# A change to a kernel

A Trainium2 kernel in raw Bass. Each change is traced through the code before it is run; then its result is given, and at the end why.

## The inputs

From the reference program:

~~~python
kernel_name = 'mk_lm_tower_d1_tok_ids1024_r4_df337a'
~~~

The reference program's inputs, by name, type and shape:

~~~text
x: int32 [8, 512]
L0_tok_weight: float32 [8000, 256]
L0_attn_w_aq: float32 [256, 8, 128]
L0_attn_w_ak: float32 [256, 8, 128]
L0_attn_w_av: float32 [256, 8, 128]
L0_attn_w_ao: float32 [8, 128, 256]
L0_ffn_Wr: float32 [256, 8]
L0_ffn_W1: float32 [8, 256, 1024]
L0_ffn_b1: float32 [8, 1024]
L0_ffn_W2: float32 [8, 1024, 256]
L0_ffn_b2: float32 [8, 256]
~~~

## The kernel

This version passes the check below. Parts that the changes do not touch are left out, as marked.

~~~python
import concourse.bass as bass
from concourse import mybir
from concourse.alu_op_type import AluOpType as ALU
from contextlib import ExitStack
F32 = mybir.dt.float32
F32R = mybir.dt.float32r
BF16 = mybir.dt.bfloat16
I32 = mybir.dt.int32
ACT = mybir.ActivationFunctionType
AX = mybir.AxisListType
P = 128
B, T, M = 8, 512, 256
H, D = 8, 128
VOCAB = 8000
N = B * T
TB = T // P
KT = M // P
NB = N // P
E, DI, TOPK = 8, 1024, 1024
EPS = 1e-5
ROWS = [(3, 0, 0, 0), (2, 1, 0, 512), (0, 1, 384, 896), (1, 0, 0, 1024)]
P_COL = {ib: col for ib, _, _, col in ROWS}
ROW_AT = {ib: k for k, (ib, _, _, _) in enumerate(ROWS)}
P_COLS = sum((ib + 1) * P for ib in range(TB))
PT_COL = {0: 0, 1: 512, 2: 896, 3: 1152}
T_FILLS = [([(2, 2), (2, 3), (3, 3)], 896), ([(0, 0), (0, 1), (0, 2), (0, 3)], 0),
           ([(1, 1), (1, 2), (1, 3)], 512)]
V_SLOT = {0: [0, 1], 1: [2], 2: [3], 3: [4], 4: [5], 5: [6], 6: [7], 7: []}
def build_attention(nc, a, ident, h2, x2, wr, shared):
    ctx = ExitStack()
    with ctx:
        def sb(name, shape, dt=F32):
            return ctx.enter_context(nc.sbuf_tensor(name, shape, dt))
        def sem(name):
            return ctx.enter_context(nc.semaphore(name))
# ... lines 36 to 47 left out
        mean_var = sb("mean_var", [P, TB, 2])
# ... lines 49 to 52 left out
        xT = [sb(f"xT_{p}", [P, KT, T], F32R) for p in ("hi", "lo")]
        q_cos, q_sin = sb("q_cos", [P, T]), sb("q_sin", [P, T])
        k_cos, k_sin = sb("k_cos", [P, T]), sb("k_sin", [P, T])
        qT = [sb(f"qT_{p}", [P, 2, T], F32R) for p in ("hi", "lo")]
        kT = [sb(f"kT_{p}", [P, 2, T], F32R) for p in ("hi", "lo")]
        v = [sb(f"v_{p}", [P, 2 * TB, 4 * D], F32R) for p in ("hi", "lo")]
        prob = sb("prob", [P, 2, P_COLS])
        mask_f = prob[:, 0, 0:P]
        row_min = sb("row_min", [P, 2, TB])
        row_sum = sb("row_sum", [P, 2, TB])
        row_inv = sb("row_inv", [P, 2, TB])
        pT = [sb(f"pT_{p}", [P, P_COLS], F32R) for p in ("hi", "lo")]
        oT = [sb(f"oT_{p}", [P, T], F32R) for p in ("hi", "lo")]
        bank = [ctx.enter_context(nc.psum_tensor(f"bank{i}", [P, 512], F32)) for i in range(8)]
        proj_ps, s_ps, r_ps = bank[0:2], bank[2:4], bank[6:8]
        o_ps, t_ps = bank[4], [bank[5], bank[4], bank[5]]
        names = """wq_in wk_in wv_in wo_in tables_in w_hi w_lo consts
            ids_in emb_in res_in stats_done aggr_done var_eps rstd_done xn_ready xt_tr xt_hi xt_lo
            q_proj k_proj v_proj q_rope k_rope q_add k_add q_hi k_hi q_lo k_lo v_hi v_lo
            s_done s_min exp_done inv_done norm_done t_done t_hi t_lo o_done o_hi o_lo
            out_done r_evac
            stats2_done aggr2_done var2_eps rstd2_done apart""".split()
        s = {n: sem(n) for n in names} | shared
        block = ctx.enter_context(nc.Block())
        def after(eng, name, count):
            if isinstance(count, int) and count <= 0:
                return
            eng.wait_ge(s[name], count)
        def alone(eng):
            eng.sem_inc(s["apart"], 1)
        def batches(eng, body):
            body(0, range(8), lambda h: h >= 0)
            with eng.Fori(1, B - 1) as b:
                body(b, range(8), lambda h: True)
            body(B - 1, range(11), lambda h: h < H)
        wsrc = {k: a[f"w{k}"].rearrange("(t p) n -> p t n", p=P) for k in "qkv"}
        wraw = {k: x2[:, 8 * i:8 * i + 8, :].rearrange("p (t g) m -> p t (g m)", t=KT)
                for i, k in enumerate("qkv")}
        wraw_o = x2[:, 24:32, :]
        out_b = a["out"].rearrange("(b p) m -> p b m", p=P)
        rows_b = a["rows"].rearrange("(b p) m -> p b m", p=P)
        @block.sync
        def _(sp):
            sp.dma_start(ids[:], a["ids"][0]).then_inc(s["ids_in"], 16)
            sp.dma_start(ident[:], a["ident"][:, :]).then_inc(s["tables_in"], 16)
            sp.dma_start(mask_f, a["mask"][:, :]).then_inc(s["tables_in"], 16)
            sp.dma_start(rope_k[:], a["rope"][:, :, :]).then_inc(s["tables_in"], 16)
            for k in "qkv":
                if k == "v":
                    sp.wait_ge(s["emb_in"], 16 * TB)
                sp.dma_start(wraw[k], wsrc[k]).then_inc(s[f"w{k}_in"], 16)
            sp.dma_start(wraw_o, a["wo"].rearrange("h d m -> d h m")).then_inc(s["wo_in"], 16)
            sp.dma_start(wr[:], a["wr"].rearrange("(t p) e -> p t e", p=P))\
                .then_inc(s["wr_in"], 16)
            def store_h2(b):
                after(sp, "r_evac", b + 1)
                sp.dma_start(out_b[:, bass.ds(b * TB, TB), :], h2[:]).then_inc(s["h2_out"], 16)
            def store_x2(b):
                after(sp, "x2_ready", TB * (b + 1))
                sp.dma_start(rows_b[:, bass.ds(b * TB, TB), 0:M], x2[:, bass.ds(b * TB, TB), :])\
                    .then_inc(s["x2_out"], 16)
            def body(b, slots, ok):
                if not (isinstance(b, int) and b == 0):
                    store_h2(b - 1)
                after(sp, "r_evac", b)
                after(sp, "emb_in", (b + 1) * 16 * TB)
                sp.dma_start(emb_res[:], emb[:]).then_inc(s["res_in"], 16)
                if len(slots) == H:
                    sp.dma_start(ids[:], a["ids"][b + 1]).then_inc(s["ids_in"], 16)
                if not (isinstance(b, int) and b == 0):
                    store_x2(b - 1)
            batches(sp, body)
            store_h2(B - 1)
        @block.gpsimd
        def _(pool):
            nc.gpsimd.memset(neg_half[:], -0.5).then_inc(s["consts"], 1)
            def gather(b, blocks):
                after(pool, "ids_in", (b + 1) * 16)
                after(pool, "res_in", b * 16)
# ... lines 132 to 174 left out
            def body(b, slots, ok):
                for h in slots:
                    n = b * H + h
                    live = ok(h) and h < H
                    if live:
                        add(b, h, "q")
                    if ok(h - 2):
                        after(pool, "inv_done", 2 * (n - 2) + 2)
                        norm(b, h - 2, [3])
                    if live:
                        low(b, h, "q")
                        add(b, h, "k")
                        low(b, h, "k")
                    if len(slots) == H and h in (3, 4, 5):
                        gather(b + 1, [h - 3])
                    if len(slots) == H and h == 6:
                        rsqrt(b + 1)
                    if ok(h - 1):
                        after(pool, "inv_done", 2 * (n - 1) + 1)
                        norm(b, h - 1, [0, 1, 2])
                    if len(slots) == H and h == 5:
                        gather(b + 1, [3])
                    if h == 4 and not (isinstance(b, int) and b == 0):
                        rsqrt2(b - 1)
            batches(pool, body)
        @block.scalar
        def _(act):
            def hi_of(out, in_, name):
                nc.scalar.activation(out, in_, ACT.Copy).then_inc(s[name], 1)
# ... lines 204 to 208 left out
            def xt(b):
                for kt in range(KT):
                    after(act, "xt_tr", KT * b + kt + 1)
                    hi_of(xT[0][:, kt, :], proj_ps[kt][:], "xt_hi")
            def exp(b, h, k):
                n = b * H + h
                ib, bk, pc, col = ROWS[k]
                w = (ib + 1) * P
                after(act, "s_min", TB * n + (1, 3, 3, 4)[k])
                after(act, "t_done", 3 * (n - 2) + 3)
                nc.scalar.activation(prob[:, h % 2, col:col + w], s_ps[bk][:, pc:pc + w], ACT.Exp,
                                     bias=row_min[:, h % 2, k:k + 1], scale=-1.0,
                                     accum_out=row_sum[:, h % 2, k:k + 1]).then_inc(s["exp_done"], 1)
# ... lines 222 to 236 left out
                after(act, "v_proj", 2 * TB * b + t + 1)
                after(act, "o_done", (b - 1) * H + 4 * (t // TB) + 4)
                hi_of(v[0][:, t, :], proj_ps[i][:], "v_hi")
            for k in "qk":
                act.wait_ge(s[f"w{k}_in"], 16)
                hi_of(w_qkv[k][0][:], wraw[k], "w_hi")
            xt(0)
# ... lines 244 to 275 left out
                        t_high(b, h - 2, 2)
                    if ok(h - 1):
                        exp(b, h - 1, 3)
            batches(act, body)
        @block.vector
        def _(dve):
            def low_of(out, in_, hi, name):
                nc.vector.tensor_tensor(out, in_, hi.bitcast(F32), ALU.subtract)\
                    .then_inc(s[name], 1)
            def stats_of(b, blocks):
                after(dve, "emb_in", (b + 1) * 16 * TB)
                for tb in blocks:
# ... lines 288 to 345 left out
            def aggregate2(b):
                after(dve, "stats2_done", 2 * b + 2)
                alone(dve)
                for tb in range(TB):
                    last = nc.vector.bn_aggr(mean_var2[:, tb, :], stats2[:, tb, :])
                last.then_inc(s["aggr2_done"], 1)
            def normalise2(b, blocks):
                after(dve, "rstd2_done", b + 1)
                if isinstance(b, int) and b == 0:
                    dve.wait_ge(s["w_lo"], 4)
                for tb in blocks:
                    nc.vector.tensor_scalar(
                        x2[:, bass.ds(b * TB + tb, 1), :].rearrange("p o m -> p (o m)"),
                        h2[:, tb, :], mean_var2[:, tb, 0:1], rstd2[:, tb:tb + 1],
                        ALU.subtract, ALU.mult).then_inc(s["x2_ready"], 1)
            def layernorm2(b, h, half):
                if isinstance(b, int) and b == 0 or h >= H:
# ... lines 363 to 435 left out
        def _(pe):
            PARTS = [(0, 0), (0, 1), (1, 0)]
# ... lines 438 to 451 left out
            def project(b, h, x):
                n = b * H + h
                ps = proj_ps[0 if x == "q" else 1]
                if h == 0:
                    after(pe, "xt_lo", KT * (b + 1))
                elif x == "q":
                    after(pe, "v_lo", 2 * TB * b + V_SLOT[h - 1][-1] + 1)
                elif h == 1:
                    after(pe, "v_lo", 2 * TB * b + 2)
                else:
                    after(pe, "k_rope", n)
                products(ps[:], [([w[:, kt, h * D:(h + 1) * D] for w in w_qkv[x]],
                                  [t[:, kt, :] for t in xT]) for kt in range(KT)])\
                    .then_inc(s[f"{x}_proj"], 1)
            def values(b, h, i):
# ... lines 467 to 521 left out
                                    stop=hh == H - 1 and ib % 2 == 1)
                if half:
                    last.then_inc(s["out_done"], 1)
            pe.wait_ge(s["tables_in"], 48)
            xt(0)
            def body(b, slots, ok):
                for h in slots:
                    n = b * H + h
                    live = ok(h) and h < H
                    if live:
                        if isinstance(b, int) and b == 0 and h == 0:
                            pe.wait_ge(s["w_lo"], 1)
                        project(b, h, "q")
                        if isinstance(b, int) and b == 0 and h == 0:
# ... lines 536 to 565 left out
                        scores(b, h - 1, [3])
                    if ok(h - 2):
                        turn(b, h - 2, 2)
            batches(pe, body)
LIST_A = 32
CH = TOPK // P
HALF = 512
DT = DI // P
ROW = M + E
def build_router(nc, a, ident, h2, x2, wr, score, score_rows, shared):
    ctx = ExitStack()
    with ctx:
        def sb(name, shape, dt=F32):
            return ctx.enter_context(nc.sbuf_tensor(name, shape, dt))
        NG = NB // TB
        xT = sb("r_xT", [P, 2, KT, TB * P])
        lT = sb("r_lT", [E, 2, TB * P])
        top = sb("r_top", [P, NB])
        total = sb("r_total", [P, NB])
        logit = sb("r_logit", [P, NB, E])
        stats, mean_var = sb("r_stats", [P, TB, 6]), sb("r_mean_var", [P, TB, 2])
        rstd, neg_half = sb("r_rstd", [P, TB]), sb("r_neg_half", [P, TB])
        x_ps = [[ctx.enter_context(nc.psum_tensor(f"rx{i}{kt}", [P, TB * P], F32))
                 for kt in range(KT)] for i in range(2)]
        lT_ps = [ctx.enter_context(nc.psum_tensor(f"r_lT_ps{i}", [E, TB * P], F32))
                 for i in range(2)]
        l_ps = ctx.enter_context(nc.psum_tensor("r_logits", [P, NB, E], F32))
        names = "r_tr r_copy0 r_copy1 r_logitsT r_lT r_logits_done r_step r_exp r_score r_const r_aggr r_eps r_rstd".split()
        s = {n: ctx.enter_context(nc.semaphore(n)) for n in names} | shared
        block = ctx.enter_context(nc.Block())
        @block.sync
        def _(sp):
            sp.wait_ge(s["x2_ready"], NB)
            sp.dma_start(a["rows"].rearrange("(b p) m -> p b m", p=P)[:, NB - TB:NB, 0:M],
                         x2[:, NB - TB:NB, :]).then_inc(s["x2_out"], 16)
            sp.wait_ge(s["r_score"], 1)
            sp.dma_start(a["rows"].rearrange("(b p) m -> p b m", p=P)[:, :, M:ROW],
                         score_rows[:]).then_inc(s["score_out"], 16)
            sp.wait_ge(s["h2_out"], 16 * B)
            sp.wait_ge(s["x2_out"], 16 * B)
        @block.gpsimd
        def _(pool):
            nc.gpsimd.memset(neg_half[:], -0.5).then_inc(s["r_const"], 1)
            pool.wait_ge(s["r_const"], 1)
            pool.wait_ge(s["r_aggr"], 1)
            nc.gpsimd.tensor_scalar(rstd[:], mean_var[:, :, 1], EPS, None, ALU.add)\
                .then_inc(s["r_eps"], 1)
            pool.wait_ge(s["r_eps"], 1)
            nc.gpsimd.tensor_tensor(rstd[:], rstd[:], neg_half[:], ALU.pow)\
                .then_inc(s["r_rstd"], 1)
        @block.vector
        def _(dve):
            step = [0]
            def chained(ins):
                step[0] += 1
                ins.then_inc(s["r_step"], 1)
                dve.wait_ge(s["r_step"], step[0])
            def copy_half(g):
                dve.wait_ge(s["r_tr"], 2 * g + 2)
                if g >= 2:
                    dve.wait_ge(s["r_logitsT"], g - 1)
                nc.vector.tensor_copy(xT[:, g % 2, 1, :], x_ps[g % 2][1][:])\
                    .then_inc(s["r_copy1"], 1)
            for tb in range(TB):
                last = nc.vector.bn_stats(stats[:, tb, :], h2[:, tb, :])
            chained(last)
            for tb in range(TB):
                last = nc.vector.bn_aggr(mean_var[:, tb, :], stats[:, tb, :])
            last.then_inc(s["r_aggr"], 1)
            for g in range(2):
                copy_half(g)
            dve.wait_ge(s["r_rstd"], 1)
            for tb in range(TB):
                nc.vector.tensor_scalar(x2[:, NB - TB + tb, :], h2[:, tb, :], mean_var[:, tb, 0:1],
                                        rstd[:, tb:tb + 1], ALU.subtract, ALU.mult)\
                    .then_inc(s["x2_ready"], 1)
            for g in range(2, NG):
                copy_half(g)
            dve.wait_ge(s["r_logits_done"], NG)
            chained(nc.vector.tensor_reduce(top[:], l_ps[:], AX.X, ALU.max))
            nc.vector.tensor_tensor(logit[:], l_ps[:], top[:].unsqueeze(2).to_broadcast([P, NB, E]),
                                    ALU.subtract).then_inc(s["r_exp"], 1)
            dve.wait_ge(s["r_exp"], 2)
            chained(nc.vector.tensor_reduce(total[:], logit[:], AX.X, ALU.add))
            chained(nc.vector.reciprocal(total[:], total[:]))
            nc.vector.tensor_tensor(score_rows[:], logit[:],
                                    total[:].unsqueeze(2).to_broadcast([P, NB, E]), ALU.mult)\
                .then_inc(s["r_score"], 1)
            nc.vector.tensor_tensor(score[:].rearrange("p e b -> p b e"), logit[:],
                                    total[:].unsqueeze(2).to_broadcast([P, NB, E]), ALU.mult)\
                .then_inc(s["r_score"], 1)
        @block.scalar
        def _(act):
            for g in range(NG + 1):
                if g < NG:
                    act.wait_ge(s["r_tr"], 2 * g + 1)
                    if g >= 2:
                        act.wait_ge(s["r_logitsT"], g - 1)
                    nc.scalar.activation(xT[:, g % 2, 0, :], x_ps[g % 2][0][:], ACT.Copy)\
                        .then_inc(s["r_copy0"], 1)
                if g >= 1:
                    u = g - 1
                    act.wait_ge(s["r_logitsT"], u + 1)
                    if u >= 2:
                        act.wait_ge(s["r_logits_done"], u - 1)
                    nc.scalar.activation(lT[:, u % 2, :], lT_ps[u % 2][:], ACT.Copy)\
                        .then_inc(s["r_lT"], 1)
            act.wait_ge(s["r_exp"], 1)
            nc.scalar.activation(logit[:], logit[:], ACT.Exp).then_inc(s["r_exp"], 1)
        @block.tensor
        def _(pe):
            pe.wait_ge(s["wr_in"], 16)
            for g in range(NG + 2):
                if g < NG:
                    pe.wait_ge(s["x2_ready"], TB * (g + 1))
                    for kt in range(KT):
                        if g >= 2:
                            pe.wait_ge(s[f"r_copy{kt}"], g - 1)
                        for tb in range(TB):
                            last = nc.tensor.transpose(x_ps[g % 2][kt][:, tb * P:(tb + 1) * P],
                                                       x2[:, TB * g + tb, kt * P:(kt + 1) * P],
                                                       ident[:])
                        last.then_inc(s["r_tr"], 1)
                if 1 <= g <= NG:
                    u = g - 1
                    if u >= 2:
                        pe.wait_ge(s["r_lT"], u - 1)
                    for kt in range(KT):
                        pe.wait_ge(s[f"r_copy{kt}"], u + 1)
                        last = nc.tensor.matmul(lT_ps[u % 2][:], wr[:, kt, :], xT[:, u % 2, kt, :],
                                                start=kt == 0, stop=kt == KT - 1)
                    last.then_inc(s["r_logitsT"], 1)
                if g >= 2:
                    u = g - 2
                    pe.wait_ge(s["r_lT"], u + 1)
                    for tb in range(TB):
                        last = nc.tensor.transpose(l_ps[:, TB * u + tb, :],
                                                   lT[:, u % 2, tb * P:(tb + 1) * P],
                                                   ident[0:E, 0:E])
                    last.then_inc(s["r_logits_done"], 1)
def build_experts(nc, a, ident, score, shared):
    ctx = ExitStack()
    with ctx:
        def sb(name, shape, dt=F32):
            return ctx.enter_context(nc.sbuf_tensor(name, shape, dt))
        def ps(name, shape=(P, 512)):
            return ctx.enter_context(nc.psum_tensor(name, list(shape), F32))
        groups_f, groups = sb("groups_f", [P, 2, P]), sb("groups", [P, 2, P], BF16)
        EH = 2
        scoreT = sb("scoreT", [P, EH, P])
        least = sb("least", [P, EH], I32)
# ... lines 717 to 741 left out
        list_tok = sb("list_tok", [LIST_A, LIST_A])
        list_f = sb("list_f", [LIST_A, LIST_A])
        tokens = [sb(f"tokens{i}", [P, CH], I32) for i in range(2)]
        raw1, raw2 = sb("raw1", [P, KT, DI]), sb("raw2", [P, DT, M])
        w1 = [[sb(f"w1_{i}{p}", [P, KT, DI], F32R) for p in ("hi", "lo")] for i in range(2)]
        w2 = [[sb(f"w2_{i}{p}", [P, DT, M], F32R) for p in ("hi", "lo")] for i in range(2)]
        b1_rows = sb("b1_rows", [E * DT, P])
        b1 = sb("b1", [P, E * DT])
        b1_e = [sb(f"b1_e{i}", [P, DT]) for i in range(2)]
        b2 = sb("b2", [P, E, M])
        got = [sb(f"got{i}", [P, CH, ROW]) for i in range(2)]
        gate = [sb(f"gate{i}", [P, CH]) for i in range(2)]
        xT = [[sb(f"e_xT{i}{p}", [P, KT, TOPK], F32R) for p in ("hi", "lo")] for i in range(2)]
# ... lines 755 to 757 left out
        up_ps = [ps("up0"), ps("up1")]
        y_ps = [[ps("y00"), ps("y01")], [ps("y10"), ps("y11")]]
        x_ps, l_ps = ps("x_ps"), ps("l_ps")
        names = """c_in b2_in c_const c_step counted totalled marked ranked turned b1_tr b1_ready
            raw_in w_hi2 w_lo2 up_done down_done h_hi h_lo e_xt_tr e_xt_hi e_xt_lo hot_ready listed
            tok_ready rows_in0 rows_in1 gate_ready y_b2 y_gated added0 added1 l_chain e_apart""".split()
        s = {n: ctx.enter_context(nc.semaphore(n)) for n in names} | shared
        block = ctx.enter_context(nc.Block())
        def after(eng, name, count):
            if isinstance(count, int) and count <= 0:
                return
            eng.wait_ge(s[name], count)
        def alone(eng):
            eng.sem_inc(s["e_apart"], 1)
        STEPS = 2 * DT
        RING = 4
        ITERATIONS = 15
        LAG = 2
# ... lines 776 to 783 left out
        def wide(x):
            return x.unsqueeze(2).to_broadcast([P, E, NB])
        @block.sync
        def _(sp):
            sp.dma_start(groups_f[:], a["groups"][:, :, :]).then_inc(s["c_in"], 16)
            sp.dma_start(b1_rows[:], a["b1"].rearrange("e (t p) -> (e t) p", p=P))\
                .then_inc(s["c_in"], 16)
            sp.dma_start(b2[:], a["b2"].rearrange("(o e) m -> o e m", o=1).to_broadcast([P, E, M]))\
                .then_inc(s["b2_in"], 16)
            def load(e):
                after(sp, "w_lo2", 2 * e)
                sp.dma_start(raw1[:], a["w1"][e].rearrange("(t p) n -> p t n", p=P))\
                    .then_inc(s["raw_in"], 16)
                sp.dma_start(raw2[:], a["w2"][e].rearrange("(t p) m -> p t m", p=P))\
                    .then_inc(s["raw_in"], 16)
            load(0)
            experts(sp, lambda e, i, more: load(e + 1) if more else None)
            for half in range(2):
                sp.wait_ge(s[f"added{half}"], 16 * TB * E)
        @block.gpsimd
        def _(pool):
            nc.gpsimd.iota(iota_i[:], [[1, LIST_A]], base=0, channel_multiplier=0)\
                .then_inc(s["c_const"], 1)
            nc.gpsimd.iota(blk_i[:], [[1, NB]], base=0, channel_multiplier=0)\
                .then_inc(s["c_const"], 1)
# ... lines 809 to 846 left out
            def body(e, i, more):
                if not (isinstance(e, int) and e == 0):
                    add(e - 1, 1 - i, 1)
                if more:
                    gather(e + 1, 1 - i)
                add(e, i, 0)
# ... lines 853 to 857 left out
            def chained(ins):
                step[0] += 1
                ins.then_inc(s["c_step"], 1)
                dve.wait_ge(s["c_step"], step[0])
# ... lines 862 to 870 left out
            nc.vector.tensor_copy(b1[:], l_ps[:, 0:E * DT]).then_inc(s["b1_ready"], 1)
# ... lines 872 to 1013 left out
            def body(e, i, more):
                for t in range(STEPS):
                    k = e * STEPS + t
                    if more and t >= 12:
                        xt_low(e + 1, 1 - i, t - 12)
                    if more and t == 15:
                        gates(e + 1, 1 - i)
                    if isinstance(e, int) and e == 0 and t in (3, 4):
                        xt_low(0, 0, t - 1)
                    if isinstance(e, int) and e == 0 and t == 4:
                        gates(0, 0)
                    after(dve, "h_hi", k + 1)
                    low(hT[1][:, t % RING, :], hid[:, t % 2, :],
                        hT[0][:, t % RING, :], "h_lo")
                    if t == LAG and not (isinstance(e, int) and e == 0):
                        results(e - 1, 1)
                    if t == DT + LAG:
                        results(e, 0)
                    if more:
                        if t == 0:
                            one_hots(e + 1)
                        if t == 5:
                            write_list(e + 1, 1 - i)
                            first_bias(e + 1, 1 - i)
                        if t in (6, 8):
                            split_weights(e + 1, 1 - i, (t - 6) // 2)
# ... lines 1040 to 1043 left out
            def hi_of(out, in_, name):
                nc.scalar.activation(out, in_, ACT.Copy).then_inc(s[name], 1)
# ... lines 1046 to 1059 left out
            def body(e, i, more):
                after(act, "b1_ready", e + 2)
                for t in range(STEPS):
                    k = e * STEPS + t
                    if more and t >= 12:
                        xt_high(e + 1, 1 - i, t - 12)
                    if isinstance(e, int) and e == 0 and t in (3, 4):
                        xt_high(0, 0, t - 1)
                    bias = b1_e[i][:, t % DT:t % DT + 1]
                    after(act, "up_done", k + 1)
                    after(act, "h_lo", k - 1)
                    nc.scalar.activation(hid[:, t % 2, :], up_ps[t % 2][:], ACT.Gelu, bias=bias)
                    after(act, "down_done", k - (RING - 1))
                    nc.scalar.activation(hT[0][:, t % RING, :], up_ps[t % 2][:], ACT.Gelu,
                                         bias=bias).then_inc(s["h_hi"], 1)
                    if more:
                        if t in (5, 7):
                            split_weights(e + 1, 1 - i, (t - 5) // 2)
            experts(act, body)
        @block.tensor
        def _(pe):
            PARTS = [(0, 0), (0, 1), (1, 0)]
# ... lines 1082 to 1148 left out
            def body(e, i, more):
                for t in range(STEPS):
                    if t == 0:
                        after(pe, "e_xt_lo", 4 * e + 2)
                        after(pe, "w_lo2", 2 * e + 2)
                    if t == DT:
                        after(pe, "e_xt_lo", 4 * e + 4)
                    up(e, i, t)
                    if t >= LAG:
                        down(e, i, t - LAG)
                    elif not (isinstance(e, int) and e == 0):
                        down(e - 1, 1 - i, STEPS + t - LAG)
                    if more and t == 2:
                        write_list(e + 1)
                    if more and 11 <= t < 15:
                        turn(e + 1, 1 - i, t - 11)
                    if isinstance(e, int) and e == 0 and t in (2, 3):
                        turn(0, 0, t)
# ... lines 1167 to 1169 left out
def build(nc, a):
    ctx = ExitStack()
    with ctx:
        def sb(name, shape):
            return ctx.enter_context(nc.sbuf_tensor(name, shape, F32))
        score, score_rows = sb("score", [P, E, NB]), sb("score_rows", [P, NB, E])
        ident = sb("ident", [P, P])
        shared = {n: ctx.enter_context(nc.semaphore(n))
                  for n in "wr_in x2_ready h2_out x2_out score_out".split()}
        with (nc.sbuf_tensor("x2", [P, NB, M], F32) as x2, nc.sbuf_tensor("h2", [P, TB, M], F32) as h2,
              nc.sbuf_tensor("wr", [P, KT, E], F32) as wr):
            build_attention(nc, a, ident, h2, x2, wr, shared)
            build_router(nc, a, ident, h2, x2, wr, score, score_rows, shared)
        build_experts(nc, a, ident, score, shared)
def kernel(x, L0_tok_weight, L0_attn_w_aq, L0_attn_w_ak, L0_attn_w_av, L0_attn_w_ao,
           L0_ffn_Wr, L0_ffn_W1, L0_ffn_b1, L0_ffn_W2, L0_ffn_b2):
    import numpy as np
# ... lines 1187 to 1208 left out
    a = {k: nc.dram_tensor(f"in_{k}", v.shape, mybir.dt.from_np(v.dtype), kind="ExternalInput").ap()
         for k, v in arrays.items()}
    a["out"] = nc.dram_tensor("out_0", (N, M), F32, kind="ExternalOutput").ap()
    a["rows"] = nc.dram_tensor("routed_rows", (N, ROW), F32, kind="Internal").ap()
# ... lines 1213 to 1216 left out
~~~

## The check

Each version is built for the chip and then run in the instruction-level simulator with its race detector on. The run must end, and the outputs must be finite and agree with the reference within bounds. A version can fail by a data race, a semaphore race, a deadlock, NaN or inf, wrong values, a read of memory that it has not written, or a refusal by the build. The simulator fills memory that was never written with NaN and refuses most reads of bytes that still belong to an earlier tile. The race detector takes semaphore waits and drains, with what follows from them, as order. Queue order serves between TensorE's matmuls and transposes, except in the row-tile case below; on another engine it does not order a compute instruction's write after an earlier compute instruction's read, whatever the distance. It also counts as data races, when nothing orders them, two engines on one PSUM bank and 32-partition quadrant, reads included; two matmuls from different row tiles of one tiling mode into one bank and quadrant; and two Pool instructions in which different Q7 cores both read or both write the same 16 partitions, the cores being counted from each operand's start partition. A wait on an engine's compute instruction covers its earlier compute instructions. Most reads of SBUF or PSUM bytes last written under another tensor's name are refused, padding included.

## Change 1, to the kernel above

~~~diff
--- before.py
+++ after.py
@@ -26,7 +26,7 @@
 T_FILLS = [([(2, 2), (2, 3), (3, 3)], 896), ([(0, 0), (0, 1), (0, 2), (0, 3)], 0),
            ([(1, 1), (1, 2), (1, 3)], 512)]
 V_SLOT = {0: [0, 1], 1: [2], 2: [3], 3: [4], 4: [5], 5: [6], 6: [7], 7: []}
-def build_attention(nc, a, ident, h2, x2, wr, shared):
+def build_attention(nc, a, ident, h2, x2_pair, x2, x2T, wr, logit, early, shared):
     ctx = ExitStack()
     with ctx:
         def sb(name, shape, dt=F32):
@@ -57,7 +57,7 @@
         kT = [sb(f"kT_{p}", [P, 2, T], F32R) for p in ("hi", "lo")]
         v = [sb(f"v_{p}", [P, 2 * TB, 4 * D], F32R) for p in ("hi", "lo")]
         prob = sb("prob", [P, 2, P_COLS])
-        mask_f = prob[:, 0, 0:P]
+        mask_f = k_cos[:, 0:P]
         row_min = sb("row_min", [P, 2, TB])
         row_sum = sb("row_sum", [P, 2, TB])
         row_inv = sb("row_inv", [P, 2, TB])
@@ -66,12 +66,13 @@
         bank = [ctx.enter_context(nc.psum_tensor(f"bank{i}", [P, 512], F32)) for i in range(8)]
         proj_ps, s_ps, r_ps = bank[0:2], bank[2:4], bank[6:8]
         o_ps, t_ps = bank[4], [bank[5], bank[4], bank[5]]
+        l_ps = proj_ps[1][:, 0:TB * E]
         names = """wq_in wk_in wv_in wo_in tables_in w_hi w_lo consts
             ids_in emb_in res_in stats_done aggr_done var_eps rstd_done xn_ready xt_tr xt_hi xt_lo
             q_proj k_proj v_proj q_rope k_rope q_add k_add q_hi k_hi q_lo k_lo v_hi v_lo
             s_done s_min exp_done inv_done norm_done t_done t_hi t_lo o_done o_hi o_lo
             out_done r_evac
-            stats2_done aggr2_done var2_eps rstd2_done apart""".split()
+            stats2_done aggr2_done var2_eps rstd2_done apart x2_tr x2_copied l_done l_kept""".split()
         s = {n: sem(n) for n in names} | shared
         block = ctx.enter_context(nc.Block())
         def after(eng, name, count):
@@ -82,13 +83,16 @@
             eng.sem_inc(s["apart"], 1)
         def batches(eng, body):
             body(0, range(8), lambda h: h >= 0)
-            with eng.Fori(1, B - 1) as b:
+            body(1, range(8), lambda h: True)
+            with eng.Fori(2, B - 1) as b:
                 body(b, range(8), lambda h: True)
             body(B - 1, range(11), lambda h: h < H)
         wsrc = {k: a[f"w{k}"].rearrange("(t p) n -> p t n", p=P) for k in "qkv"}
-        wraw = {k: x2[:, 8 * i:8 * i + 8, :].rearrange("p (t g) m -> p t (g m)", t=KT)
-                for i, k in enumerate("qkv")}
-        wraw_o = x2[:, 24:32, :]
+        wraw = {"q": early["raw1"][:],
+                "k": early["raw2"][:].rearrange("p (t g) m -> p t (g m)", t=KT),
+                "v": x2_pair[:].rearrange("p t n -> p (t n)").rearrange("p (t n) -> p t n", t=KT)}
+        wraw_o = prob[:].rearrange("p i c -> p (i c)")[:, 0:H * M]\
+            .rearrange("p (h m) -> p h m", h=H)
         out_b = a["out"].rearrange("(b p) m -> p b m", p=P)
         rows_b = a["rows"].rearrange("(b p) m -> p b m", p=P)
         @block.sync
@@ -104,13 +108,15 @@
             sp.dma_start(wraw_o, a["wo"].rearrange("h d m -> d h m")).then_inc(s["wo_in"], 16)
             sp.dma_start(wr[:], a["wr"].rearrange("(t p) e -> p t e", p=P))\
                 .then_inc(s["wr_in"], 16)
+            sp.dma_start(early["groups_f"][:], a["groups"][:, :, :]).then_inc(s["c_in"], 16)
+            sp.dma_start(early["b1_rows"][:], a["b1"].rearrange("e (t p) -> (e t) p", p=P))\
+                .then_inc(s["c_in"], 16)
             def store_h2(b):
                 after(sp, "r_evac", b + 1)
                 sp.dma_start(out_b[:, bass.ds(b * TB, TB), :], h2[:]).then_inc(s["h2_out"], 16)
             def store_x2(b):
                 after(sp, "x2_ready", TB * (b + 1))
-                sp.dma_start(rows_b[:, bass.ds(b * TB, TB), 0:M], x2[:, bass.ds(b * TB, TB), :])\
-                    .then_inc(s["x2_out"], 16)
+                sp.dma_start(rows_b[:, bass.ds(b * TB, TB), 0:M], x2).then_inc(s["x2_out"], 16)
             def body(b, slots, ok):
                 if not (isinstance(b, int) and b == 0):
                     store_h2(b - 1)
@@ -122,6 +128,10 @@
                 if not (isinstance(b, int) and b == 0):
                     store_x2(b - 1)
             batches(sp, body)
+            sp.dma_start(early["raw1"][:], a["w1"][0].rearrange("(t p) n -> p t n", p=P))\
+                .then_inc(s["raw_in"], 16)
+            sp.dma_start(early["raw2"][:], a["w2"][0].rearrange("(t p) m -> p t m", p=P))\
+                .then_inc(s["raw_in"], 16)
             store_h2(B - 1)
         @block.gpsimd
         def _(pool):
@@ -214,6 +224,8 @@
                 n = b * H + h
                 ib, bk, pc, col = ROWS[k]
                 w = (ib + 1) * P
+                if isinstance(b, int) and b == 0 and h == 0 and k == 0:
+                    act.wait_ge(s["w_lo"], 4)
                 after(act, "s_min", TB * n + (1, 3, 3, 4)[k])
                 after(act, "t_done", 3 * (n - 2) + 3)
                 nc.scalar.activation(prob[:, h % 2, col:col + w], s_ps[bk][:, pc:pc + w], ACT.Exp,
@@ -237,6 +249,15 @@
                 after(act, "v_proj", 2 * TB * b + t + 1)
                 after(act, "o_done", (b - 1) * H + 4 * (t // TB) + 4)
                 hi_of(v[0][:, t, :], proj_ps[i][:], "v_hi")
+            def x2_copy(b, kt):
+                after(act, "x2_tr", KT * b + kt + 1)
+                nc.scalar.activation(x2T[:, kt, :], proj_ps[1][:], ACT.Copy)\
+                    .then_inc(s["x2_copied"], 1)
+            def keep_logits(b):
+                after(act, "l_done", b + 1)
+                nc.scalar.activation(
+                    logit[:, bass.ds(b * TB, TB), :],
+                    l_ps.rearrange("p (t e) -> p t e", e=E), ACT.Copy).then_inc(s["l_kept"], 1)
             for k in "qk":
                 act.wait_ge(s[f"w{k}_in"], 16)
                 hi_of(w_qkv[k][0][:], wraw[k], "w_hi")
@@ -276,6 +297,10 @@
                         t_high(b, h - 2, 2)
                     if ok(h - 1):
                         exp(b, h - 1, 3)
+                    if h in (5, 6) and not (isinstance(b, int) and b == 0):
+                        x2_copy(b - 1, h - 5)
+                    if h == 7 and not (isinstance(b, int) and b == 0):
+                        keep_logits(b - 1)
             batches(act, body)
         @block.vector
         def _(dve):
@@ -351,11 +376,11 @@
                 last.then_inc(s["aggr2_done"], 1)
             def normalise2(b, blocks):
                 after(dve, "rstd2_done", b + 1)
-                if isinstance(b, int) and b == 0:
-                    dve.wait_ge(s["w_lo"], 4)
+                after(dve, "x2_out", 16 * b)
+                after(dve, "x2_tr", KT * b)
                 for tb in blocks:
                     nc.vector.tensor_scalar(
-                        x2[:, bass.ds(b * TB + tb, 1), :].rearrange("p o m -> p (o m)"),
+                        x2[:, tb, :],
                         h2[:, tb, :], mean_var2[:, tb, 0:1], rstd2[:, tb:tb + 1],
                         ALU.subtract, ALU.mult).then_inc(s["x2_ready"], 1)
             def layernorm2(b, h, half):
@@ -454,12 +479,16 @@
                 ps = proj_ps[0 if x == "q" else 1]
                 if h == 0:
                     after(pe, "xt_lo", KT * (b + 1))
+                    if x == "k" and not (isinstance(b, int) and b < 2):
+                        after(pe, "l_kept", b - 1)
                 elif x == "q":
                     after(pe, "v_lo", 2 * TB * b + V_SLOT[h - 1][-1] + 1)
                 elif h == 1:
                     after(pe, "v_lo", 2 * TB * b + 2)
                 else:
                     after(pe, "k_rope", n)
+                    if h in (6, 7) and not (isinstance(b, int) and b == 0):
+                        after(pe, "x2_copied", KT * (b - 1) + h - 5)
                 products(ps[:], [([w[:, kt, h * D:(h + 1) * D] for w in w_qkv[x]],
                                   [t[:, kt, :] for t in xT]) for kt in range(KT)])\
                     .then_inc(s[f"{x}_proj"], 1)
@@ -522,7 +551,26 @@
                                     stop=hh == H - 1 and ib % 2 == 1)
                 if half:
                     last.then_inc(s["out_done"], 1)
+            def x2_turn(b, kt, n):
+                after(pe, "x2_ready", TB * (b + 1))
+                after(pe, "k_rope", n + 1)
+                for tb in range(TB):
+                    last = nc.tensor.transpose(proj_ps[1][:, tb * P:(tb + 1) * P],
+                                               x2[:, tb, kt * P:(kt + 1) * P], ident[:])
+                last.then_inc(s["x2_tr"], 1)
+            def logits(b, live_xt):
+                after(pe, "x2_copied", KT * (b + 1))
+                if live_xt:
+                    after(pe, "xt_lo", KT * (b + 3))
+                for tb in range(TB):
+                    for kt in range(KT):
+                        last = nc.tensor.matmul(l_ps[:, tb * E:(tb + 1) * E],
+                                                x2T[:, kt, tb * P:(tb + 1) * P], wr[:, kt, :],
+                                                start=tb == 0 and kt == 0,
+                                                stop=tb == TB - 1 and kt == KT - 1)
+                last.then_inc(s["l_done"], 1)
             pe.wait_ge(s["tables_in"], 48)
+            pe.wait_ge(s["wr_in"], 16)
             xt(0)
             def body(b, slots, ok):
                 for h in slots:
@@ -566,41 +614,38 @@
                         scores(b, h - 1, [3])
                     if ok(h - 2):
                         turn(b, h - 2, 2)
+                    if h in (5, 6) and not (isinstance(b, int) and b == 0):
+                        x2_turn(b - 1, h - 5, n)
+                    if h == 7 and not (isinstance(b, int) and b == 0):
+                        logits(b - 1, len(slots) == H)
             batches(pe, body)
 LIST_A = 32
 CH = TOPK // P
 HALF = 512
 DT = DI // P
 ROW = M + E
-def build_router(nc, a, ident, h2, x2, wr, score, score_rows, shared):
+def build_router(nc, a, ident, h2, x2, x2T, wr, logit, score, score_rows, shared):
     ctx = ExitStack()
     with ctx:
         def sb(name, shape, dt=F32):
             return ctx.enter_context(nc.sbuf_tensor(name, shape, dt))
-        NG = NB // TB
-        xT = sb("r_xT", [P, 2, KT, TB * P])
-        lT = sb("r_lT", [E, 2, TB * P])
+        OLD = NB - TB
         top = sb("r_top", [P, NB])
         total = sb("r_total", [P, NB])
-        logit = sb("r_logit", [P, NB, E])
         stats, mean_var = sb("r_stats", [P, TB, 6]), sb("r_mean_var", [P, TB, 2])
         rstd, neg_half = sb("r_rstd", [P, TB]), sb("r_neg_half", [P, TB])
-        x_ps = [[ctx.enter_context(nc.psum_tensor(f"rx{i}{kt}", [P, TB * P], F32))
-                 for kt in range(KT)] for i in range(2)]
-        lT_ps = [ctx.enter_context(nc.psum_tensor(f"r_lT_ps{i}", [E, TB * P], F32))
-                 for i in range(2)]
-        l_ps = ctx.enter_context(nc.psum_tensor("r_logits", [P, NB, E], F32))
-        names = "r_tr r_copy0 r_copy1 r_logitsT r_lT r_logits_done r_step r_exp r_score r_const r_aggr r_eps r_rstd".split()
+        x_ps = [ctx.enter_context(nc.psum_tensor(f"rx{kt}", [P, TB * P], F32)) for kt in range(KT)]
+        l_ps = ctx.enter_context(nc.psum_tensor("r_logits", [P, TB, E], F32))
+        names = "r_tr r_copy0 r_copy1 r_logits_done r_step r_sub r_exp r_score r_const r_aggr r_eps r_rstd".split()
         s = {n: ctx.enter_context(nc.semaphore(n)) for n in names} | shared
         block = ctx.enter_context(nc.Block())
+        rows_b = a["rows"].rearrange("(b p) m -> p b m", p=P)
         @block.sync
         def _(sp):
             sp.wait_ge(s["x2_ready"], NB)
-            sp.dma_start(a["rows"].rearrange("(b p) m -> p b m", p=P)[:, NB - TB:NB, 0:M],
-                         x2[:, NB - TB:NB, :]).then_inc(s["x2_out"], 16)
-            sp.wait_ge(s["r_score"], 1)
-            sp.dma_start(a["rows"].rearrange("(b p) m -> p b m", p=P)[:, :, M:ROW],
-                         score_rows[:]).then_inc(s["score_out"], 16)
+            sp.dma_start(rows_b[:, OLD:NB, 0:M], x2).then_inc(s["x2_out"], 16)
+            sp.wait_ge(s["r_score"], 4)
+            sp.dma_start(rows_b[:, :, M:ROW], score_rows[:]).then_inc(s["score_out"], 16)
             sp.wait_ge(s["h2_out"], 16 * B)
             sp.wait_ge(s["x2_out"], 16 * B)
         @block.gpsimd
@@ -620,97 +665,78 @@
                 step[0] += 1
                 ins.then_inc(s["r_step"], 1)
                 dve.wait_ge(s["r_step"], step[0])
-            def copy_half(g):
-                dve.wait_ge(s["r_tr"], 2 * g + 2)
-                if g >= 2:
-                    dve.wait_ge(s["r_logitsT"], g - 1)
-                nc.vector.tensor_copy(xT[:, g % 2, 1, :], x_ps[g % 2][1][:])\
-                    .then_inc(s["r_copy1"], 1)
+            def below_top(blocks, src):
+                n = blocks.stop - blocks.start
+                chained(nc.vector.tensor_reduce(top[:, blocks], src, AX.X, ALU.max))
+                nc.vector.tensor_tensor(logit[:, blocks, :], src,
+                                        top[:, blocks].unsqueeze(2).to_broadcast([P, n, E]),
+                                        ALU.subtract).then_inc(s["r_sub"], 1)
+            def shares(blocks, k):
+                n = blocks.stop - blocks.start
+                dve.wait_ge(s["r_exp"], k)
+                chained(nc.vector.tensor_reduce(total[:, blocks], logit[:, blocks, :], AX.X, ALU.add))
+                chained(nc.vector.reciprocal(total[:, blocks], total[:, blocks]))
+                over = total[:, blocks].unsqueeze(2).to_broadcast([P, n, E])
+                nc.vector.tensor_tensor(score_rows[:, blocks, :], logit[:, blocks, :], over,
+                                        ALU.mult).then_inc(s["r_score"], 1)
+                nc.vector.tensor_tensor(score[:, :, blocks].rearrange("p e b -> p b e"),
+                                        logit[:, blocks, :], over, ALU.mult)\
+                    .then_inc(s["r_score"], 1)
+            old, new = slice(0, OLD), slice(OLD, NB)
             for tb in range(TB):
                 last = nc.vector.bn_stats(stats[:, tb, :], h2[:, tb, :])
             chained(last)
             for tb in range(TB):
                 last = nc.vector.bn_aggr(mean_var[:, tb, :], stats[:, tb, :])
             last.then_inc(s["r_aggr"], 1)
-            for g in range(2):
-                copy_half(g)
+            below_top(old, logit[:, old, :])
             dve.wait_ge(s["r_rstd"], 1)
+            dve.wait_ge(s["x2_out"], 16 * (B - 1))
             for tb in range(TB):
-                nc.vector.tensor_scalar(x2[:, NB - TB + tb, :], h2[:, tb, :], mean_var[:, tb, 0:1],
+                nc.vector.tensor_scalar(x2[:, tb, :], h2[:, tb, :], mean_var[:, tb, 0:1],
                                         rstd[:, tb:tb + 1], ALU.subtract, ALU.mult)\
                     .then_inc(s["x2_ready"], 1)
-            for g in range(2, NG):
-                copy_half(g)
-            dve.wait_ge(s["r_logits_done"], NG)
-            chained(nc.vector.tensor_reduce(top[:], l_ps[:], AX.X, ALU.max))
-            nc.vector.tensor_tensor(logit[:], l_ps[:], top[:].unsqueeze(2).to_broadcast([P, NB, E]),
-                                    ALU.subtract).then_inc(s["r_exp"], 1)
-            dve.wait_ge(s["r_exp"], 2)
-            chained(nc.vector.tensor_reduce(total[:], logit[:], AX.X, ALU.add))
-            chained(nc.vector.reciprocal(total[:], total[:]))
-            nc.vector.tensor_tensor(score_rows[:], logit[:],
-                                    total[:].unsqueeze(2).to_broadcast([P, NB, E]), ALU.mult)\
-                .then_inc(s["r_score"], 1)
-            nc.vector.tensor_tensor(score[:].rearrange("p e b -> p b e"), logit[:],
-                                    total[:].unsqueeze(2).to_broadcast([P, NB, E]), ALU.mult)\
-                .then_inc(s["r_score"], 1)
+            shares(old, 1)
+            dve.wait_ge(s["r_tr"], 2)
+            nc.vector.tensor_copy(x2T[:, 1, :], x_ps[1][:]).then_inc(s["r_copy1"], 1)
+            dve.wait_ge(s["r_logits_done"], 1)
+            below_top(new, l_ps[:])
+            shares(new, 2)
         @block.scalar
         def _(act):
-            for g in range(NG + 1):
-                if g < NG:
-                    act.wait_ge(s["r_tr"], 2 * g + 1)
-                    if g >= 2:
-                        act.wait_ge(s["r_logitsT"], g - 1)
-                    nc.scalar.activation(xT[:, g % 2, 0, :], x_ps[g % 2][0][:], ACT.Copy)\
-                        .then_inc(s["r_copy0"], 1)
-                if g >= 1:
-                    u = g - 1
-                    act.wait_ge(s["r_logitsT"], u + 1)
-                    if u >= 2:
-                        act.wait_ge(s["r_logits_done"], u - 1)
-                    nc.scalar.activation(lT[:, u % 2, :], lT_ps[u % 2][:], ACT.Copy)\
-                        .then_inc(s["r_lT"], 1)
-            act.wait_ge(s["r_exp"], 1)
-            nc.scalar.activation(logit[:], logit[:], ACT.Exp).then_inc(s["r_exp"], 1)
+            act.wait_ge(s["r_sub"], 1)
+            nc.scalar.activation(logit[:, 0:OLD, :], logit[:, 0:OLD, :], ACT.Exp)\
+                .then_inc(s["r_exp"], 1)
+            act.wait_ge(s["r_tr"], 1)
+            nc.scalar.activation(x2T[:, 0, :], x_ps[0][:], ACT.Copy).then_inc(s["r_copy0"], 1)
+            act.wait_ge(s["r_sub"], 2)
+            nc.scalar.activation(logit[:, OLD:NB, :], logit[:, OLD:NB, :], ACT.Exp)\
+                .then_inc(s["r_exp"], 1)
         @block.tensor
         def _(pe):
-            pe.wait_ge(s["wr_in"], 16)
-            for g in range(NG + 2):
-                if g < NG:
-                    pe.wait_ge(s["x2_ready"], TB * (g + 1))
-                    for kt in range(KT):
-                        if g >= 2:
-                            pe.wait_ge(s[f"r_copy{kt}"], g - 1)
-                        for tb in range(TB):
-                            last = nc.tensor.transpose(x_ps[g % 2][kt][:, tb * P:(tb + 1) * P],
-                                                       x2[:, TB * g + tb, kt * P:(kt + 1) * P],
-                                                       ident[:])
-                        last.then_inc(s["r_tr"], 1)
-                if 1 <= g <= NG:
-                    u = g - 1
-                    if u >= 2:
-                        pe.wait_ge(s["r_lT"], u - 1)
-                    for kt in range(KT):
-                        pe.wait_ge(s[f"r_copy{kt}"], u + 1)
-                        last = nc.tensor.matmul(lT_ps[u % 2][:], wr[:, kt, :], xT[:, u % 2, kt, :],
-                                                start=kt == 0, stop=kt == KT - 1)
-                    last.then_inc(s["r_logitsT"], 1)
-                if g >= 2:
-                    u = g - 2
-                    pe.wait_ge(s["r_lT"], u + 1)
-                    for tb in range(TB):
-                        last = nc.tensor.transpose(l_ps[:, TB * u + tb, :],
-                                                   lT[:, u % 2, tb * P:(tb + 1) * P],
-                                                   ident[0:E, 0:E])
-                    last.then_inc(s["r_logits_done"], 1)
-def build_experts(nc, a, ident, score, shared):
+            pe.wait_ge(s["x2_ready"], NB)
+            for kt in range(KT):
+                for tb in range(TB):
+                    last = nc.tensor.transpose(x_ps[kt][:, tb * P:(tb + 1) * P],
+                                               x2[:, tb, kt * P:(kt + 1) * P], ident[:])
+                last.then_inc(s["r_tr"], 1)
+            for kt in range(KT):
+                pe.wait_ge(s[f"r_copy{kt}"], 1)
+            for tb in range(TB):
+                for kt in range(KT):
+                    last = nc.tensor.matmul(l_ps[:, tb, :], x2T[:, kt, tb * P:(tb + 1) * P],
+                                            wr[:, kt, :], start=tb == 0 and kt == 0,
+                                            stop=tb == TB - 1 and kt == KT - 1)
+            last.then_inc(s["r_logits_done"], 1)
+def build_experts(nc, a, ident, score, early, shared):
     ctx = ExitStack()
     with ctx:
         def sb(name, shape, dt=F32):
             return ctx.enter_context(nc.sbuf_tensor(name, shape, dt))
         def ps(name, shape=(P, 512)):
             return ctx.enter_context(nc.psum_tensor(name, list(shape), F32))
-        groups_f, groups = sb("groups_f", [P, 2, P]), sb("groups", [P, 2, P], BF16)
+        groups_f, b1_rows, raw1, raw2 = (early[n] for n in ("groups_f", "b1_rows", "raw1", "raw2"))
+        groups = sb("groups", [P, 2, P], BF16)
         EH = 2
         scoreT = sb("scoreT", [P, EH, P])
         least = sb("least", [P, EH], I32)
@@ -742,10 +768,8 @@
         list_tok = sb("list_tok", [LIST_A, LIST_A])
         list_f = sb("list_f", [LIST_A, LIST_A])
         tokens = [sb(f"tokens{i}", [P, CH], I32) for i in range(2)]
-        raw1, raw2 = sb("raw1", [P, KT, DI]), sb("raw2", [P, DT, M])
         w1 = [[sb(f"w1_{i}{p}", [P, KT, DI], F32R) for p in ("hi", "lo")] for i in range(2)]
         w2 = [[sb(f"w2_{i}{p}", [P, DT, M], F32R) for p in ("hi", "lo")] for i in range(2)]
-        b1_rows = sb("b1_rows", [E * DT, P])
         b1 = sb("b1", [P, E * DT])
         b1_e = [sb(f"b1_e{i}", [P, DT]) for i in range(2)]
         b2 = sb("b2", [P, E, M])
@@ -758,8 +782,8 @@
         up_ps = [ps("up0"), ps("up1")]
         y_ps = [[ps("y00"), ps("y01")], [ps("y10"), ps("y11")]]
         x_ps, l_ps = ps("x_ps"), ps("l_ps")
-        names = """c_in b2_in c_const c_step counted totalled marked ranked turned b1_tr b1_ready
-            raw_in w_hi2 w_lo2 up_done down_done h_hi h_lo e_xt_tr e_xt_hi e_xt_lo hot_ready listed
+        names = """b2_in c_const c_step counted totalled marked ranked turned b1_tr b1_ready
+            w_hi2 w_lo2 up_done down_done h_hi h_lo e_xt_tr e_xt_hi e_xt_lo hot_ready listed
             tok_ready rows_in0 rows_in1 gate_ready y_b2 y_gated added0 added1 l_chain e_apart""".split()
         s = {n: ctx.enter_context(nc.semaphore(n)) for n in names} | shared
         block = ctx.enter_context(nc.Block())
@@ -785,9 +809,6 @@
             return x.unsqueeze(2).to_broadcast([P, E, NB])
         @block.sync
         def _(sp):
-            sp.dma_start(groups_f[:], a["groups"][:, :, :]).then_inc(s["c_in"], 16)
-            sp.dma_start(b1_rows[:], a["b1"].rearrange("e (t p) -> (e t) p", p=P))\
-                .then_inc(s["c_in"], 16)
             sp.dma_start(b2[:], a["b2"].rearrange("(o e) m -> o e m", o=1).to_broadcast([P, E, M]))\
                 .then_inc(s["b2_in"], 16)
             def load(e):
@@ -796,7 +817,6 @@
                     .then_inc(s["raw_in"], 16)
                 sp.dma_start(raw2[:], a["w2"][e].rearrange("(t p) m -> p t m", p=P))\
                     .then_inc(s["raw_in"], 16)
-            load(0)
             experts(sp, lambda e, i, more: load(e + 1) if more else None)
             for half in range(2):
                 sp.wait_ge(s[f"added{half}"], 16 * TB * E)
@@ -1174,13 +1194,18 @@
             return ctx.enter_context(nc.sbuf_tensor(name, shape, F32))
         score, score_rows = sb("score", [P, E, NB]), sb("score_rows", [P, NB, E])
         ident = sb("ident", [P, P])
+        early = {"groups_f": sb("groups_f", [P, 2, P]), "b1_rows": sb("b1_rows", [E * DT, P]),
+                 "raw1": sb("raw1", [P, KT, DI]), "raw2": sb("raw2", [P, DT, M])}
         shared = {n: ctx.enter_context(nc.semaphore(n))
-                  for n in "wr_in x2_ready h2_out x2_out score_out".split()}
-        with (nc.sbuf_tensor("x2", [P, NB, M], F32) as x2, nc.sbuf_tensor("h2", [P, TB, M], F32) as h2,
-              nc.sbuf_tensor("wr", [P, KT, E], F32) as wr):
-            build_attention(nc, a, ident, h2, x2, wr, shared)
-            build_router(nc, a, ident, h2, x2, wr, score, score_rows, shared)
-        build_experts(nc, a, ident, score, shared)
+                  for n in "wr_in c_in raw_in x2_ready h2_out x2_out score_out".split()}
+        with (nc.sbuf_tensor("x2", [P, 2, TB * M], F32) as x2_pair,
+              nc.sbuf_tensor("h2", [P, TB, M], F32) as h2, nc.sbuf_tensor("wr", [P, KT, E], F32) as wr,
+              nc.sbuf_tensor("logit", [P, NB, E], F32) as logit):
+            x2 = x2_pair[:, 0, :].rearrange("p (t m) -> p t m", m=M)
+            x2T = x2_pair[:, 1, :].rearrange("p (t n) -> p t n", t=KT)
+            build_attention(nc, a, ident, h2, x2_pair, x2, x2T, wr, logit, early, shared)
+            build_router(nc, a, ident, h2, x2, x2T, wr, logit, score, score_rows, shared)
+        build_experts(nc, a, ident, score, early, shared)
 def kernel(x, L0_tok_weight, L0_attn_w_aq, L0_attn_w_ak, L0_attn_w_av, L0_attn_w_ao,
            L0_ffn_Wr, L0_ffn_W1, L0_ffn_b1, L0_ffn_W2, L0_ffn_b2):
     import numpy as np
~~~

### Trace

1. Hunks in order.
- `build_attention` takes `x2_pair, x2, x2T, logit, early`.
- `mask_f` moves from `prob` to `k_cos[:, 0:P]`.
- `l_ps` is 32 columns of `proj_ps[1]`. New semaphores: `x2_tr x2_copied l_done l_kept`.
- Batch 1 is unrolled and `Fori` runs 2..6.
- Raw weights: q in `raw1`, k in `raw2`, v in `x2_pair`, o in `prob`.
- SP: `c_in` loads move early, `store_x2` stores the single-batch `x2`, and expert 0's weights are prefetched after the batches.
- ACT: `w_lo` 4 wait before the first exp; `x2_copy`, `keep_logits`.
- DVE: `normalise2` drops the `w_lo` wait and gains `x2_out` and `x2_tr` waits.
- PE: `l_kept`/`x2_copied` waits in `project`; `x2_turn`, `logits`, `wr_in`.
- Router is rewritten for 28 old and 4 new blocks. Experts take `early`; `load(0)` is removed.

2. Shapes. q: `raw1` is [128,2,1024]. k: `raw2` [128,8,256] viewed as [128,2,1024]. v: `x2_pair` [128,2,1024]. o: `prob` has 2*1280 = 2560 columns, of which 2048 are used as [128,8,256]. All match 256x1024 or 8x128x256. SBUF: `x2` goes from 32 KiB to 8 KiB, while `early` adds 17.5 KiB and `logit` 1 KiB to the attention phase, so it shrinks by 5.5 KiB. Router PSUM is three tensors. Space closes.

3. Does ACT's first exp overwrite raw wo in `prob`? `act.wait_ge(s["w_lo"], 4)` stands before it. Four low splits (q, k, v, o) mean DVE has read all the raw data, each after its ACT high copy. Could the wait hang? Only if the o split sits behind this exp on ACT or DVE; that placement is in omitted lines and is not assumed.

4. `normalise2` lost `w_lo` 4, and DVE queue order does not protect a write after an earlier read. Batch 0's `normalise2` runs in batch 1. Its `rstd2_done` follows from batch 0's output, hence from exps, hence from ACT's `w_lo` 4 wait. That chain covers the v split's reads. `x2T` writes by ACT follow ACT's own wait. Closed.

5. Mask in `k_cos`: DMA waits to 48 on `tables_in` remain. The reader of `mask_f` is omitted. The first `k_cos` write follows `k_proj`, which follows `xt_lo` and `w_lo` 1, so a mask conversion earlier than those on DVE is covered. The printed lines show no contradiction.

6. `x2` reuse. `normalise2(b)` waits `x2_out` 16*b and `x2_tr` 2*b. For b=0 both are skipped (Python int, because batch 1 is unrolled). For b=1: 16 and 2, store 0 and both turns of batch 0. For b=6: 96 and 12. `store_x2(b)` waits `x2_ready` 4(b+1), so one store is in flight at a time and the semaphore is not ambiguous. Router: DVE waits `x2_out` 112 = 7 stores before writing.

7. Bank 1 in a middle trip, b=3. Slot 5: k of head 5, n=29; `x2_turn(2,0,29)` waits `x2_ready` 12 and `k_rope` 30. ACT `x2_copy(2,0)` waits `x2_tr` 5. Slot 6's k projection waits `x2_copied` 2*2+1 = 5. Slot 6 turns the second half; slot 7's k waits 6. Values from slot 1 on seem to use bank 0, since k waits only for `k_rope`. Slot 7: `logits(2, True)` waits `x2_copied` 6 and `xt_lo` 10, which is xt(4). Then `keep_logits(2)` waits `l_done` 3, and `project(4,0,"k")` waits `l_kept` 3. For b=2 it waits 1, given by batch 1. Counts agree.

8. Last batch, b=7, slot 7: `logits(6, False)` waits only `x2_copied` 14. Bank 1 was just given head 7's k projection, which DVE must read in rope. Is the logits write ordered after that read? No printed line names `k_rope` 64. Other slot-7 PE waits do come first: `scores(b, h - 1, [3])` reuses S bank 0, also used by row 0, so it needs row 0's exp, which waits `s_min`, a DVE result of head 6 in this slot. `turn(b, h - 2, 2)` needs the previous user of bank 5 to be evacuated. If DVE issues rope k before either of those, the order follows, since a wait on an engine's compute instruction covers its earlier compute instructions. DVE's body order and the bodies of `scores` and `turn` are omitted, so this is likely but not shown.

9. Does PE's slot-5 wait for `x2_ready` hang? Pool issues `rsqrt2(b-1)` at the end of slot 4. DVE must normalise all four blocks without PE's slot-6 products. `layernorm2` is partly omitted. Pool's slot-4 position makes slot 5 feasible.

10. `x2T` write after read: `x2_copy(b,0)` waits for `x2_turn(b,0)`, which PE issues after `logits(b-1)`. The Trainium skill says MATMULs complete in program order, so the old reads are over. Closed.

11. Logits accumulation: one `start` at tb=0, kt=0 clears the bank's bits; per the Trainium skill's PSUM page, the later groups' first matmuls, on disjoint columns, overwrite and kt=1 adds. Stationary `x2T` [128,128] and moving `wr` [128,8] give tokens by experts, the layout of `logit`. `wr_in` is waited before use. Values hold.

12. Raw prefetch: SP has passed `x2_ready` 28 in `store_x2(6)`, which follows all weight splits. `raw_in` starts at 32 for expert 0 as before, and `load(e+1)` still waits `w_lo2`. The tensors keep one name across phases. `c_in` also totals 32.

13. Router: `x2_ready` reaches 28+4 = 32. `r_sub` 1 leads to `r_exp` 1, then `shares(old,1)`; `r_sub` 2 leads to `r_exp` 2. Each reduce, and the reciprocal, is chained before use. `r_score` totals 4, which SP waits for. PE writes `x_ps[1]` while ACT reads `x_ps[0]`: different banks. `l_ps` is the only PSUM input of its subtract. DVE's copy of half 1 waits `r_tr` 2, and PE waits both copies. No cycle.

14. Weighing. No printed line gives a certain fault. The riskiest new access is the last batch's logits write to `proj_ps[1]` after head 7's rope read; what would close it is the `s_min`/exp chain under `scores(b, h - 1, [3])`, with DVE's order unseen. Next come the o split's place before the first exp and the slot of `normalise2`. The counts elsewhere are exact, so the forecast is a pass, with a data race as the main alternative.

Verdict before the run: it passes the check (chance of passing: 64 in 100).

### Result

The version passed the check. It also gave the right result on a Trainium2 chip.

## Why change 1 passed

A near version failed with a data race:

~~~text
RaceCondition: Single-core race (core 0)
WRITE(x2) without proper synchronization with prior op READ(x2) that updates x2_out to 112, but this WRITE only waited on x2_out >= 96. The prior op is SDMA packets on HWDGE queue of SP (qSPDynamicHW) engines 0,1,2,3,4,5,6,7,8,9,10,11,12,13,14,15 (#39 on engine 0).
Prior Instruction I-120 :  SP DMACopy wait:S[x2_ready]>=28 out=[dt.float32@routed_rows_set+811008:[[264, 128], [33792, 4], [1, 256]]] in=[dt.float32@x2_set:[[2048, 128], [256, 4], [1, 256]]] queue=qSPDynamicHW mode=Copy oob_is_err=True cce_op=AluOpType.bypass single_packet=False ant_dge_precooked=True  update:S[x2_out]+=16
[cut]
~~~

From that version to this one:

~~~diff
--- before.py
+++ after.py
@@ -692,4 +692,5 @@
             below_top(old, logit[:, old, :])
             dve.wait_ge(s["r_rstd"], 1)
+            dve.wait_ge(s["x2_out"], 16 * (B - 1))
             for tb in range(TB):
                 nc.vector.tensor_scalar(x2[:, tb, :], h2[:, tb, :], mean_var[:, tb, 0:1],
~~~

The most easily broken place is the reuse of `x2`. It now holds one batch, so the router overwrites the bytes that `store_x2(6)` reads. Inside attention, `after(dve, "x2_out", 16 * b)` guards each rewrite. Its last use, for b = 6, reaches only 96, six stores.

The seventh store waits `x2_ready` 28 and takes `x2_out` from 96 to 112. The router's first `tensor_scalar` into `x2[:, tb, :]` therefore needs `dve.wait_ge(s["x2_out"], 16 * (B - 1))`, which is 112. Without that line the near version failed: the message names a write to `x2`, a pending read by I-120 (`x2_ready`>=28, updating `x2_out` to 112), and a writer that had waited only for 96. The writing instruction is cut off; it is likely that `tensor_scalar`.

In the kernel before the change, the router wrote `x2[:, NB - TB + tb, :]`, blocks 28 to 31, and the seventh store read blocks 24 to 27, so separate bytes protected it.

The deciding rule is in the Trainium skill's DMA page: only the full completion increment means a DMA has finished. SP having issued the store, or DVE having left the attention block, does not say so. The message agrees. The version with the line passed the simulator and, separately, gave the right result on the chip.

The trace in hindsight. The forecast was right. Step 6 decided it: it counted 96 for b = 6 and 112 = 7 stores for the router, though without saying what the missing 16 would expose. 

Step 14 ranked the last logits write to `proj_ps[1]` as the riskiest access and left the `k_rope` 64 order open. The pass shows that this order holds for the race detector; which omitted line gives it is not shown. It also settles the possible hangs of steps 3 and 9.

Steps 3, 4, 5, 7, 8 and 9 rested partly on left-out lines: the o split's place, the slot of `normalise2`, the mask's reader, the bank used by `values`, the body of `scores`, and DVE's order.

To carry over. When a buffer that held every batch shrinks to one reused batch, check each later phase's first write against the last DMA that still reads it, and count the completion semaphore to that DMA's full increment.
